# A change to a kernel

A Trainium2 kernel in raw Bass. Each change is traced through the code before it is run; then its result is given, and at the end why.

## The inputs

From the reference program:

~~~python
kernel_name = 'mk_gnn_preln_d1_gnn_r8_6732b0'
~~~

The reference program's inputs, by name, type and shape:

~~~text
x: float32 [12500, 256]
src: int32 [212500]
dst: int32 [212500]
edge_attr_128: float32 [212500, 128]
node_vec1: float32 [12500, 1]
node_vec1_n2: float32 [12500, 1]
L0_gnn_z_in: float32 [512, 256]
L0_gnn_z_out: float32 [512, 256]
L0_gnn_W_cent: float32 [1, 256]
L0_gnn_b_cent: float32 [256]
L0_gnn_W_vor: float32 [1, 256]
L0_gnn_b_vor: float32 [256]
L0_gnn_W_sum: float32 [128, 256]
L0_gnn_b_sum: float32 [256]
~~~

## The kernel

This version passes the check below. Parts that the changes do not touch are left out, as marked.

~~~python
from contextlib import ExitStack
import concourse.bass as bass
from concourse import mybir
ALU = mybir.AluOpType
AXIS = mybir.AxisListType
ACT = mybir.ActivationFunctionType
F32 = mybir.dt.float32
BF16 = mybir.dt.bfloat16
F16 = mybir.dt.float16
I32 = mybir.dt.int32
P = 128
TABLES = 0
QUAD = 4
LOAD_TILES = 5
EDGE_SLOTS = 6
NODE_P = 125
WIDE_P = 112
STORE_WINDOWS = 5
X_WINDOWS = 5
HEAD = 100
EPS = 1e-5
SEGMENT_QUADS = (25, 185, 130, 76)
ROW_GROUPS = (2, 2, 2, 2)
SORT_WINDOWS = 100
PIECE_SLOTS = 12
HOT_SLOTS = 9
PIECE_AHEAD = 3
PIECE_LAG = 5
PIECE_END = 6
ROWS_LOADED = 4
GROUPS_LOADED = 8
FOLD_LAG = (4, 6, 6, 2)
BANK_PIECES = (3, 3, 3, 1)
GATHERS = 15
GUEST_GATHERS = 18
GUEST_LEAD = 12
INDEX_RING = 8
INDEX_FIRST = 2
HOT_RING = 5
COUNT_RING = 4
LOAD_AHEAD = 4
ROW_SLOTS = 55
REST_STORE = 6
REST_LOAD = 10
MARK = 2.0 ** 18
COUNT_LAG = 3
TURN_LAG = 4
PRODUCT_LAG = 5
ADD_LAG = 7
Z_LAG = 9
BACK = 28
BACK_LAG = 25
COUNTED = 2
BUDGET = 5.3
BACKLOG = 2.0
BASE = (0.7, 1.2, 2.5)
COST = {"keys": (8.0, 0.0, 0.0), "totals": (0.33, 0.35, 0.0), "starts": (2.0, 0.0, 0.0), "lists": (8.0, 2.0, 0.0),
        "hist": (0.7, 1.0, 0.0), "stats": (0.62, 0.0, 0.0), "degrees": (2.0, 0.0, 0.0), "indegrees": (0.3, 0.0, 0.0),
        "clear": (0.0, 0.0, 2.5), "node": (2.3, 0.0, 1.3), "piece2": (0.75, 0.66, 0.0)}
def gnn_kernel(nc, x, src, dst, edge, cent, vor, z_in, z_out, w_cent, b_cent, w_vor, b_vor, w_sum, b_sum,
               tables, out):
    N, D = x.shape
    E, F = edge.shape
    DEG = z_in.shape[0]
    KZ = DEG // P
    FULL = E // P
    REST = E - FULL * P
    NT = FULL + (REST > 0)
    NQ = -(-NT // QUAD)
    NW = N // NODE_P
    SW = SORT_WINDOWS
    LOC = NODE_P
    ROW, SUM, KEY = F + 2, F + 1, F + 1
    NTP = NQ * QUAD
    NLOAD = FULL // LOAD_TILES
    assert N == NW * NODE_P and NODE_P <= P and NW <= P and F == P and NW == SW
    assert NT % QUAD == 1 and REST > 0 and FULL % LOAD_TILES == 0 and DEG % P == 0
    assert NW % X_WINDOWS == 0 and DEG <= 2048 and sum(SEGMENT_QUADS) == NQ and SW * QUAD <= 512
    NS = len(SEGMENT_QUADS)
    CLEARS = 5
    GUESTS = NW - ROW_SLOTS
    assert GUESTS <= ROW_SLOTS and GUESTS % X_WINDOWS == 0 and ROW_SLOTS % X_WINDOWS == 0 and X_WINDOWS == STORE_WINDOWS
    batches = ((0, GUESTS), (GUESTS, NW))
    REST_PARTS = GUESTS // X_WINDOWS
    X_ORDER = list(range(ROW_SLOTS // X_WINDOWS, NW // X_WINDOWS)) + list(range(REST_PARTS, ROW_SLOTS // X_WINDOWS)) + list(
        range(REST_PARTS))
    order = [i * X_WINDOWS + w for i in X_ORDER for w in range(X_WINDOWS)]
    x_quad = [SEGMENT_QUADS[0] + 4 + 2 * j if i >= REST_PARTS else NQ for j, i in enumerate(X_ORDER)]
    out_quad = [0] * REST_PARTS
    quad0 = [sum(SEGMENT_QUADS[:s]) for s in range(NS + 1)]
    def segment_of(q):
        return max(s for s in range(NS) if quad0[s] <= q)
    edges_in = [(quad0[s + 1] - quad0[s]) * QUAD * P if s + 1 < NS else E - quad0[s] * QUAD * P for s in range(NS)]
    assert max(edges_in) + P < MARK and all(q * QUAD % LOAD_TILES == 0 for q in quad0[:NS])
    rows_in = [P * g for g in ROW_GROUPS]
    GMAX = max(ROW_GROUPS)
    pieces = [edges_in[s] // rows_in[s] + SW for s in range(NS)]
    piece0 = [sum(pieces[:s]) for s in range(NS + 1)]
    CMAX = max(pieces)
    assert CMAX <= 512
    area = [nc.dram_tensor(f"sorted{s}", (edges_in[s] + rows_in[s], ROW), F32).ap() for s in range(NS)]
    def tiles(q):
        return range(min(QUAD, NT - q * QUAD))
    def scattered(slot, n):
        return sum(1 for c in range(min(n, FULL)) if c // LOAD_TILES % EDGE_SLOTS == slot)
    key_chunks = [(0, 0, HEAD), (0, HEAD, NTP // 2), (0, NTP // 2, NT), (1, 0, NTP // 2), (1, NTP // 2, NT)]
    KEYS = len(key_chunks)
    SRC_KEYS = 3
    assert HEAD >= SEGMENT_QUADS[0] * QUAD
    side = [[] for _ in range(NQ)]
    todo = {"totals": [(segment_of(h), ("totals", h, 0)) for h in range(quad0[1], NQ)],
            "piece": [(s, ("piece", s, c)) for s in range(NS - 1) for c in range(pieces[s])],
            "hist": [(0, ("hist", n, 0)) for n in range(NQ)] + [(0, ("indegrees", 0, 0))],
            "node": [x for b, (j0, j1) in enumerate(batches) for x in [(0, ("degrees", b, 0))]
                     + [(0, ("node", j, (j > j0) + 2 * (j < j1))) for j in range(j0, j1 + 1)]],
            "stats": [(0, ("stats", j, 0)) for j in range(NW)]}
    KEYS1 = quad0[1] + KEYS - SRC_KEYS
    STATS0 = quad0[1] + 40
    backlog = [0.0, 0.0, 0.0]
    def cost(item):
        return COST[f"piece{ROW_GROUPS[item[1]]}" if item[0] == "piece" else item[0]]
    def put(q, item):
        side[q].append(item)
        for e in range(3):
            backlog[e] += cost(item)[e]
    put(4, ("lists", 0, 0))
    for i in range(CLEARS):
        put(2 + 4 * i, ("clear", i, 0))
    for i in range(1, SRC_KEYS):
        put(3 * i - 1, ("keys", i, 0))
    for i in range(SRC_KEYS, KEYS):
        put(quad0[1] + i - SRC_KEYS, ("keys", i, 0))
    for s in range(1, NS):
        put(quad0[s] - 4, ("starts", s, 0))
        put(quad0[s] + PIECE_LAG + 1, ("lists", s, 0))
    backlog = [0.0, 0.0, 0.0]
    for q in range(2, NQ):
        s = segment_of(q)
        for e in range(3):
            backlog[e] = max(0.0, backlog[e] + BASE[e] - BUDGET)
        left = [x for x in todo["totals"] if x[0] == s + 1]
        if left and q >= quad0[s] + (6 if s == 0 else 10):
            for _ in range(min(-(-len(left) // max(1, quad0[s + 1] - 4 - q)), len(left))):
                put(q, todo["totals"].pop(0)[1])
        ready = max((o for o in range(NS - 1) if q >= quad0[o + 1] + PIECE_LAG), default=-1)
        left = [x for x in todo["piece"] if x[0] <= ready]
        if left:
            end = quad0[ready + 2] + PIECE_LAG if ready + 2 < NS else NQ + PIECE_END
            for _ in range(min(-(-len(left) // max(1, end - q)), len(left))):
                put(q, todo["piece"].pop(0)[1])
        for _ in range(2):
            j = NW - len(todo["stats"])
            if j < NW and q >= (STATS0 if j < GUESTS else max(x_quad[j // X_WINDOWS], STATS0) + 12):
                put(q, todo["stats"].pop(0)[1])
        for line in ("hist", "node"):
            while q >= KEYS1 and todo[line]:
                kind, b, part = todo[line][0][1]
                if kind == "degrees" and NW - len(todo["stats"]) < (GUESTS, NW)[b]:
                    break
                if max(backlog[e] + min(COST[kind][e], BUDGET) for e in range(3)) > BUDGET + BACKLOG:
                    break
                put(q, todo[line].pop(0)[1])
                if kind == "node" and part % 2 and b % X_WINDOWS == 0 and b <= GUESTS:
                    out_quad[b // X_WINDOWS - 1] = q + REST_STORE
                    x_quad[X_ORDER.index(b // X_WINDOWS - 1)] = q + REST_LOAD
                if kind in ("node", "degrees"):
                    break
    assert not todo["totals"] and not todo["stats"]
    after = [x[1] for kind in ("piece", "hist", "node") for x in todo[kind]]
    side_ahead = [side[q] for q in range(PIECE_AHEAD, NQ)]
    side_ahead = [sum(side[0:PIECE_AHEAD + 1], [])] + side_ahead[1:] + [after] + [[] for _ in range(PIECE_AHEAD - 1)]
    assert len(side_ahead) == NQ
    ahead = pieces[NS - 1] - SW
    tail_adds = sorted([(4 + w * (ahead + 20) // ROW_SLOTS if w < ROW_SLOTS
                         else ahead + BACK_LAG + (w - ROW_SLOTS) * (NW - BACK_LAG - 5) // GUESTS, "z_in", w) for w in range(NW)]
                       + [(ahead + ADD_LAG + w, "product", w) for w in range(NW)]
                       + [(ahead + Z_LAG + w, "z_out", w) for w in range(NW)])
    added = {(kind, w): n + 1 for n, (_, kind, w) in enumerate(tail_adds)}
    guests = [("z_in", w) for _, kind, w in tail_adds if kind == "z_in" and w >= ROW_SLOTS]
    others = [(kind, w) for _, kind, w in tail_adds if kind == "z_out" or kind == "z_in" and w < ROW_SLOTS]
    step_of = {(kind, w): at for at, kind, w in tail_adds}
    lead = {g: step_of[g] - ahead if n < GUEST_GATHERS else GUEST_LEAD for n, g in enumerate(guests)}
    z_order = sorted(guests + others, key=lambda g: (step_of[g] - lead.get(g, 0), g[0] == "z_out"))
    ring_of = {g: (ring, n, order_) for ring, order_ in enumerate((others, guests)) for n, g in enumerate(order_)}
    store_start = list(range(0, SW - STORE_WINDOWS + 1, STORE_WINDOWS)) + [SW - 2, SW]
    with ExitStack() as ctx:
        def sb(name, shape, dt=F32):
            return ctx.enter_context(nc.sbuf_tensor(name, shape, dt))
        def sem(name):
            return ctx.enter_context(nc.semaphore(name))
        base = sb("base", [P, ROW_SLOTS, D])
        acc = sb("acc", [P, SW, SUM])
        assert 6 * NTP <= ROW_SLOTS * D
        work = base[:, :, :].rearrange("p a b -> p (a b)")
        src_i = work[:, 0:NT].bitcast(I32)
        dst_i = work[:, NTP:NTP + NT].bitcast(I32)
        edge_ring = sb("edge_ring", [P, EDGE_SLOTS, LOAD_TILES, ROW])
        z_rows = edge_ring[:, :, :, :].rearrange("p a b f -> p (a b f)")[:, 0:GATHERS * D].rearrange("p (a n) -> p a n", n=D)
        edge_last = sb("edge_last", [P, ROW])
        key_f = sb("key_f", [P, NTP])
        src_w = sb("src_w", [P, NTP], BF16)
        hot_dh = sb("hot_dh", [P, COUNT_RING, 2, LOC, 2], BF16)
        hot_dl = sb("hot_dl", [P, COUNT_RING, 2, NW, 2], BF16)
        dst_parts = sb("dst_parts", [P, 2, NTP], BF16)
        gate_normed = sb("gate_normed", [P, 6 * D])
        gate = gate_normed[:, 0:4 * D].rearrange("p (b n) -> p b n", b=2)
        normed = gate_normed[:, 4 * D:6 * D].rearrange("p (b n) -> p b n", b=2)
        hot_w = sb("hot_w", [P, HOT_RING, 2, SW, 2], BF16)
        hot_t = sb("hot_t", [P, COUNT_RING, 2, SW, 2], BF16)
        z_places = ([z_rows[:, i, :] for i in range(GATHERS)],
                    [area_[:, i * D:(i + 1) * D] for area_ in (dst_parts[:, :, :].rearrange("p k t -> p (k t)").bitcast(F32),
                                                               key_f, gate_normed) for i in range(GUEST_GATHERS // 3)])
        ident = sb("ident", [P, P])
        before_b = sb("before_b", [P, P], BF16)
        after_b = sb("after_b", [P, P], BF16)
        unmark_b = sb("unmark_b", [P, P], BF16)
        ones_b = sb("ones_b", [P, P], BF16)
        ones_f = sb("ones_f", [P, 1])
        mark_col = sb("mark_col", [P, 1])
        zero_col = sb("zero_col", [P, 1])
        pid = sb("pid", [P, 1])
        valid = sb("valid", [P, 2])
        iota_h = sb("iota_h", [P, LOC, 2], BF16)
        iota_c = sb("iota_c", [P, CMAX], F16)
        junk = sb("junk", [P, QUAD, SW], BF16)
        pos_f = sb("pos_f", [P, 4, QUAD])
        pos_i = sb("pos_i", [P, INDEX_RING, QUAD], I32)
        counts = sb("counts", [P, max(SW * QUAD, CMAX)])
        upto = sb("upto", [P, max(SW * QUAD, CMAX)])
        start_of = sb("start_of", [P, 2, SW * QUAD])
        lists = sb("lists", [P, 5, SW])
        n_int = sb("n_int", [P, 2, SW], I32)
        cols = sb("cols", [P, 2])
        row_f = counts[:, 0:CMAX]
        step = upto[:, 0:CMAX]
        row_i = sb("row_i", [P, CMAX], I32)
        wkey = sb("wkey", [P, 2, CMAX])
        piece_ring = sb("piece_ring", [P, PIECE_SLOTS, GMAX, ROW])
        hot_n = sb("hot_n", [P, HOT_SLOTS, GMAX, LOC])
        sumT = hot_t[:, :, :, :, :].rearrange("p b g w t -> p (b g w t)").bitcast(F32)[:, 0:2 * LOC].rearrange("p (b n) -> p b n", b=2)
        vec_cols = sb("vec_cols", [P, 2, NW])
        rows_b = sb("rows_b", [P, 5, D])
        w_sb = sb("w_sb", [P, D])
        stats = sb("stats", [P, 2, 6])
        meanvar = sb("meanvar", [P, NW, 2])
        rstd = sb("rstd", [P, 3, NW])
        shift = sb("shift", [P, NW])
        deg_i = sb("deg_i", [P, NW], I32)
        out_i = sb("out_i", [P, NW], I32)
        fill = piece_ring[:, 0, :, :].rearrange("p k f -> p (k f)")
        iota_n = piece_ring[:, 1, :, :].rearrange("p k f -> p (k f)")[:, 0:P]
        bank = [ctx.enter_context(nc.psum_tensor(f"bank{i}", [P, 512], F32)) for i in range(8)]
        ps_rank = bank[0][:, 0:SW * QUAD]
        ps_total = bank[1]
        ps_piece = [[bank[2], bank[3]] if s == 0 else [bank[2], bank[3], bank[5]] for s in range(NS)]
        iota_ps = bank[4][:, 0:LOC]
        iota_pair = bank[4][:, P:P + LOC].bitcast(BF16).rearrange("p (n t) -> p n t", t=2)
        ps_in_count = bank[5][0:LOC, 0:NW]
        ps_sumT = bank[0:2]
        ps_y = bank[6:8]
        ps_gate = bank[7][0:NODE_P, 0:2 * D]
        s_src_in = sem("s_src_in")
        s_dst_in = sem("s_dst_in")
        s_const_in = sem("s_const_in")
        s_fill_out = sem("s_fill_out")
        s_edge = [sem(f"s_edge{i}") for i in range(EDGE_SLOTS)]
        s_edge_last = sem("s_edge_last")
        s_x = [sem(f"s_x{i}") for i in range(NW // X_WINDOWS)]
        s_scatter = [sem(f"s_scatter{i}") for i in range(EDGE_SLOTS)]
        s_scatter_last = sem("s_scatter_last")
        s_piece_in = [sem(f"s_piece_in{i}") for i in range(PIECE_SLOTS)]
        s_z_row = ([sem(f"s_z_row{i}") for i in range(GATHERS)], [sem(f"s_z_guest{i}") for i in range(GUEST_GATHERS)])
        s_out = [sem(f"s_out{i}") for i in range(REST_PARTS)]
        s_out_late = sem("s_out_late")
        s_guest = [sem(f"s_guest{i}") for i in range(REST_PARTS)]
        s_made = sem("s_made")
        s_cleared = sem("s_cleared")
        s_acc_clear = sem("s_acc_clear")
        s_keys = sem("s_keys")
        s_chain = sem("s_chain")
        s_hot_t = sem("s_hot_t")
        s_snap = sem("s_snap")
        s_sumT = sem("s_sumT")
        s_sumT_sb = sem("s_sumT_sb")
        s_total = sem("s_total")
        s_starts = sem("s_starts")
        s_list_row = sem("s_list_row")
        s_list_col = sem("s_list_col")
        s_step = sem("s_step")
        s_first_row = sem("s_first_row")
        s_first_taken = sem("s_first_taken")
        s_window_of = sem("s_window_of")
        s_lists = sem("s_lists")
        s_hot_w = sem("s_hot_w")
        s_rank = sem("s_rank")
        s_pos = sem("s_pos")
        s_based = sem("s_based")
        s_index = sem("s_index")
        s_row_key = sem("s_row_key")
        s_hot_n = sem("s_hot_n")
        s_piece = sem("s_piece")
        s_summed = sem("s_summed")
        s_hot = sem("s_hot")
        s_count = sem("s_count")
        s_mean = sem("s_mean")
        s_var = sem("s_var")
        s_root = sem("s_root")
        s_deg = sem("s_deg")
        s_in_deg = sem("s_in_deg")
        s_out_deg = sem("s_out_deg")
        s_pre = sem("s_pre")
        s_norm = sem("s_norm")
        s_gate = sem("s_gate")
        s_node = sem("s_node")
        s_y = sem("s_y")
        s_bias = sem("s_bias")
        s_y_bank = sem("s_y_bank")
        s_added = sem("s_added")
        def piece_sums(s, c):
            many = BANK_PIECES[s]
            place = c % many
            return ps_piece[s][c // many % len(ps_piece[s])][0:LOC, place * SUM:(place + 1) * SUM]
        def pieces_of_bank(s, c):
            many = BANK_PIECES[s]
            return min((c // many + 1) * many, pieces[s])
        def by_partition(ap):
            return ap.rearrange("(p w) d -> p w d", w=NW)
        def wait_scattered(eng, n):
            for slot in range(EDGE_SLOTS):
                if scattered(slot, n):
                    eng.wait_ge(s_scatter[slot], 16 * scattered(slot, n))
            if n > FULL:
                eng.wait_ge(s_scatter_last, 16)
        def loaded(engine, ap, top):
            return nc.values_load_multi_w_load_instructions(
                ap, engines=[engine], min_val=0, max_val=top,
                skip_runtime_bounds_check_because="the lists hold numbers that are clamped to this range when they are made")[1]
        class Rows:
            def __init__(self, eng, engine, s):
                self.eng, self.engine, self.s, self.values = eng, engine, s, []
            def load(self, c):
                eng, s = self.eng, self.s
                n = piece0[s] + c
                if c == 0:
                    eng.wait_ge(s_fill_out, 16 * NS)
                    wait_scattered(eng, min(quad0[s + 1] * QUAD, NT))
                    eng.wait_ge(s_lists, s + 1)
                if c % ROWS_LOADED == 0:
                    self.values = loaded(self.engine, row_i[32 * (s % 2):32 * (s % 2) + 1,
                                                            c:min(c + ROWS_LOADED, pieces[s])], edges_in[s])
                if n >= PIECE_SLOTS:
                    eng.wait_ge(s_piece, n - PIECE_SLOTS + 1)
                row = self.values[c % ROWS_LOADED]
                eng.dma_start(piece_ring[:, n % PIECE_SLOTS, 0:ROW_GROUPS[s], :].rearrange("p k f -> p (k f)"),
                              area[s][bass.ds(row, rows_in[s]), :].rearrange("(p k) f -> p (k f)", k=ROW_GROUPS[s])
                              ).then_inc(s_piece_in[n % PIECE_SLOTS], 16)
        block = ctx.enter_context(nc.Block())
        @block.sync
        def _(sp):
            sp.dma_start(src_i[:, 0:FULL], src[0:FULL * P].rearrange("(p t) -> p t", p=P)).then_inc(s_src_in, 16)
            def load_edges(g):
                if g >= EDGE_SLOTS:
                    sp.wait_ge(s_scatter[g % EDGE_SLOTS], 16 * LOAD_TILES * (g // EDGE_SLOTS))
                sp.dma_start(edge_ring[:, g % EDGE_SLOTS, :, 0:F],
                             edge[0:FULL * P, :].rearrange("(p t) f -> p t f", p=P)[
                                 :, g * LOAD_TILES:(g + 1) * LOAD_TILES, :]).then_inc(s_edge[g % EDGE_SLOTS], 16)
            load_edges(0)
            sp.dma_start(dst_i[:, 0:FULL], dst[0:FULL * P].rearrange("(p t) -> p t", p=P)).then_inc(s_dst_in, 16)
            for g in range(1, EDGE_SLOTS):
                load_edges(g)
            sp.wait_ge(s_cleared, 1)
            sp.dma_start(edge_last[0:REST, 0:F], edge[FULL * P:E, :]).then_inc(s_edge_last, 16)
            for s in range(NS):
                sp.dma_start(area[s][edges_in[s]:edges_in[s] + rows_in[s], :].rearrange("(p k) f -> p (k f)", p=P),
                             fill[:, 0:ROW_GROUPS[s] * ROW]).then_inc(s_fill_out, 16)
            for k, v in enumerate((cent, vor)):
                sp.dma_start(vec_cols[0:NODE_P, k, :], v.rearrange("(p w) o -> p (w o)", w=NW)).then_inc(s_const_in, 16)
            for k, v in enumerate((w_cent, w_vor, b_cent, b_vor, b_sum)):
                row = v if k < 2 else v.rearrange("(o d) -> o d", o=1)
                sp.dma_start(rows_b[:, k, :], row[0].partition_broadcast(P)).then_inc(s_const_in, 16)
            sp.dma_start(w_sb[:, :], w_sum).then_inc(s_const_in, 16)
            def x_windows(j):
                i = X_ORDER[j]
                w0, w1 = i * X_WINDOWS, (i + 1) * X_WINDOWS
                at = w0 % ROW_SLOTS
                if i < REST_PARTS:
                    sp.wait_ge(s_guest[i], 32)
                for p0, p1 in ((0, WIDE_P), (WIDE_P, NODE_P)):
                    sp.dma_start(base[p0:p1, at:at + X_WINDOWS, :], by_partition(x)[p0:p1, w0:w1, :]).then_inc(s_x[j], 16)
            def guests_out(i):
                w0 = ROW_SLOTS + i * X_WINDOWS
                sp.wait_ge(s_node, (i + 1) * X_WINDOWS)
                for p0, p1 in ((0, WIDE_P), (WIDE_P, NODE_P)):
                    sp.dma_start(by_partition(out)[p0:p1, w0:w0 + X_WINDOWS, :],
                                 base[p0:p1, i * X_WINDOWS:(i + 1) * X_WINDOWS, :]).then_inc(s_guest[i], 16)
            def guests_in(i):
                w0 = ROW_SLOTS + i * X_WINDOWS
                sp.wait_ge(s_out[i], 32)
                for p0, p1 in ((0, WIDE_P), (WIDE_P, NODE_P)):
                    sp.dma_start(base[p0:p1, i * X_WINDOWS:(i + 1) * X_WINDOWS, :],
                                 by_partition(out)[p0:p1, w0:w0 + X_WINDOWS, :]).then_inc(s_guest[i], 16)
            rows = [Rows(sp, mybir.EngineType.SP, s) for s in range(NS)]
            for q in range(NQ):
                for g in range(EDGE_SLOTS, NLOAD):
                    if -(-(g - EDGE_SLOTS + 1) * LOAD_TILES // QUAD) + LOAD_AHEAD == q:
                        load_edges(g)
                if q == x_quad[0]:
                    sp.wait_ge(s_keys, KEYS)
                for j, at in enumerate(x_quad):
                    if at == q:
# ... lines 411 to 414 left out
                for what, s, i in side_ahead[q]:
                    if what == "piece":
                        rows[s].load(i)
            for c in range(pieces[NS - 1]):
                rows[NS - 1].load(c)
                i, left = divmod(c - ahead - BACK, X_WINDOWS)
                if left == 0 and 0 <= i < REST_PARTS:
# ... lines 422 to 426 left out
        def _(pool):
# ... lines 428 to 436 left out
            for q in range(NQ):
                pool.wait_ge(s_index, q + 1)
                for t in tiles(q):
# ... lines 440 to 442 left out
                    if c < FULL:
# ... lines 444 to 446 left out
                        g.indirect_dma_start(rows, bass.IndirectOffsetOnAxis(index, 0), edge_ring[:, slot, at, :],
                                             None).then_inc(s_scatter[slot], 16)
                    else:
                        pool.wait_ge(s_row_key, NLOAD + 1)
                        g.indirect_dma_start(rows, bass.IndirectOffsetOnAxis(index[0:REST, :], 0),
# ... lines 452 to 467 left out
        def _(dve):
            v = nc.vector
            chained = [0]
            def mark(ins):
                chained[0] += 1
                ins.then_inc(s_chain, 1)
                return chained[0]
            def need(count):
                dve.wait_ge(s_chain, count)
            def link(ins):
                need(mark(ins))
# ... lines 479 to 500 left out
            dve.wait_ge(s_made, 3)
            link(v.tensor_copy(bank[4][:, P:P + LOC], iota_h[:, :, :].rearrange("p n t -> p (n t)").bitcast(F32)))
            link(v.tensor_scalar(valid[:, 0:1], pid[:, :], float(REST), None, ALU.is_lt))
            link(v.tensor_scalar(valid[:, 1:2], valid[:, 0:1], -1.0, None, ALU.add))
# ... lines 505 to 529 left out
            def hot_tiles(to, keys_, h, n):
                part = keys_[:, h * QUAD:(h + 1) * QUAD].rearrange("p (g t) -> p g t", g=2)
                return v.tensor_tensor(to, part.unsqueeze(2).to_broadcast([P, 2, n, 2]),
                                       iota_pair[:, 0:n, :].unsqueeze(1).to_broadcast([P, 2, n, 2]), ALU.is_equal)
            def totals(h):
                if h >= COUNT_RING:
                    dve.wait_ge(s_total, h - COUNT_RING + 1)
                hot_tiles(hot_t[:, h % COUNT_RING, :, :, :], src_w, h, SW).then_inc(s_hot_t, 1)
            def by_window(ap):
                return ap.rearrange("p (g w t) -> p w g t", g=2, t=2)
            def starts(s):
                dve.wait_ge(s_total, quad0[s + 1])
                if s >= 2:
                    dve.wait_ge(s_rank, quad0[s - 1] + 1)
                many = counts[:, 0:SW * QUAD]
                v.tensor_copy(many.rearrange("p (w g t) -> p w g t", g=2, t=2),
                              by_window(ps_total[:, 0:SW * QUAD])).then_inc(s_snap, 1)
                dve.wait_ge(s_snap, s + 1)
                link(v.tensor_tensor_scan(upto[:, 0:SW * QUAD], ones_f[:, 0:1].to_broadcast([P, SW * QUAD]),
                                           many, 0.0, ALU.mult, ALU.add))
                v.tensor_tensor(start_of[:, s % 2, :], upto[:, 0:SW * QUAD], many, ALU.subtract).then_inc(s_starts, 1)
                dve.wait_ge(s_starts, s + 1)
            def make_lists(s):
                b = s % 2
                C = pieces[s]
# ... lines 555 to 574 left out
                if s >= 2:
                    dve.wait_ge(s_summed, piece0[s - 1])
                at = slice(32 * b, 32 * b + 1)
                v.tensor_scalar(row_i[at, 0:C], row_f[at, 0:C], float(edges_in[s]), None, ALU.min).then_inc(s_first_taken, 1)
# ... lines 579 to 582 left out
            def piece(s, c):
                n = piece0[s] + c
                if c == 0:
                    dve.wait_ge(s_lists, s + 1)
                dve.wait_ge(s_piece_in[n % PIECE_SLOTS], 16 * (n // PIECE_SLOTS + 1))
                if n >= HOT_SLOTS:
                    dve.wait_ge(s_piece, n - HOT_SLOTS + 1)
                G = ROW_GROUPS[s]
                v.scalar_tensor_tensor(out=hot_n[:, n % HOT_SLOTS, 0:G, :],
                                       in0=iota_ps.unsqueeze(1).to_broadcast([P, G, LOC]),
                                       scalar=wkey[:, s % 2, c:c + 1],
                                       in1=piece_ring[:, n % PIECE_SLOTS, 0:G, KEY:ROW].to_broadcast([P, G, LOC]),
                                       op0=ALU.add, op1=ALU.is_equal).then_inc(s_hot_n, 1)
                lag = FOLD_LAG[s]
                if c >= lag:
                    fold(s, c - lag)
# ... lines 599 to 602 left out
            def fold(s, c):
                n = piece0[s] + c
                if n == 0:
                    dve.wait_ge(s_acc_clear, CLEARS)
                if c % GROUPS_LOADED == 0:
                    groups[:] = loaded(mybir.EngineType.DVE, row_i[64 + 32 * (s % 2):65 + 32 * (s % 2),
                                                                   c:min(c + GROUPS_LOADED, pieces[s])], SW - 1)
                dve.wait_ge(s_piece, piece0[s] + pieces_of_bank(s, c))
                if n > 0:
                    dve.wait_ge(s_summed, n)
                to = acc[0:LOC, bass.ds(groups[c % GROUPS_LOADED], 1), :].rearrange("p o f -> p (o f)")
                v.tensor_tensor(to, piece_sums(s, c), to, ALU.add).then_inc(s_summed, 1)
            def hist(h):
                b = h % COUNT_RING
                if h >= COUNT_RING:
                    dve.wait_ge(s_count, h - COUNT_RING + 1)
                hot_tiles(hot_dl[:, b, :, :, :], dst_parts[:, 1, :], h, NW)
                hot_tiles(hot_dh[:, b, :, :, :], dst_parts[:, 0, :], h, LOC).then_inc(s_hot, 1)
            def indegrees():
                dve.wait_ge(s_count, NQ)
                v.tensor_scalar(deg_i[0:LOC, :], ps_in_count, DEG - 1.0, None, ALU.min).then_inc(s_in_deg, 1)
            def stat(w):
                if w % X_WINDOWS == 0:
                    dve.wait_ge(s_x[w // X_WINDOWS], 32)
                if w >= 2:
                    dve.wait_ge(s_mean, w - 1)
                link(v.bn_stats(stats[0:NODE_P, w % 2, :], base[0:NODE_P, order[w] % ROW_SLOTS, :]))
                v.bn_aggr(meanvar[0:NODE_P, w, :], stats[0:NODE_P, w % 2, :]).then_inc(s_mean, 1)
                if w + 1 in (GUESTS, NW):
                    w0 = 0 if w < GUESTS else GUESTS
                    dve.wait_ge(s_mean, w + 1)
                    v.tensor_scalar(rstd[0:NODE_P, 0, w0:w + 1], meanvar[0:NODE_P, w0:w + 1, 1], EPS, None,
                                    ALU.add).then_inc(s_var, 1)
            def degrees(b):
                ws = slice(*batches[b])
                dve.wait_ge(s_root, b + 1)
                link(v.reciprocal(rstd[0:NODE_P, 2, ws], rstd[0:NODE_P, 1, ws]))
                v.scalar_tensor_tensor(out=shift[0:NODE_P, ws], in0=meanvar[0:NODE_P, ws, 0], scalar=-1.0,
                                       in1=rstd[0:NODE_P, 2, ws], op0=ALU.mult, op1=ALU.mult).then_inc(s_deg, 1)
                dve.wait_ge(s_const_in, 16 * 8)
            def node_args(w):
                b = w % 2
                if w >= 2:
                    dve.wait_ge(s_node, w - 1)
                for k in range(2):
                    last = v.scalar_tensor_tensor(out=gate[0:NODE_P, b, k * D:(k + 1) * D], in0=rows_b[0:NODE_P, k, :],
                                                  scalar=vec_cols[0:NODE_P, k, order[w]:order[w] + 1], in1=rows_b[0:NODE_P, 2 + k, :],
                                                  op0=ALU.mult, op1=ALU.add)
                    if k == 0:
                        yield
                last.then_inc(s_pre, 1)
                yield
            def node_sum(w):
                b = w % 2
                row = base[0:NODE_P, order[w] % ROW_SLOTS, :]
                dve.wait_ge(s_norm, w + 1)
                m = mark(v.tensor_tensor(row, row, normed[0:NODE_P, b, :], ALU.add))
# ... lines 660 to 667 left out
            def node(w, parts):
                works = ([node_args(w)] if parts >= 2 else []) + ([node_sum(w - 1)] if parts % 2 else [])
                while works:
                    works = [x for x in works if next(x, "done") != "done"]
            def count_out(i):
                w0, w1 = i * COUNTED, (i + 1) * COUNTED
                dve.wait_ge(s_summed, piece0[NS - 1] + ahead + w1)
                v.tensor_scalar(out_i[0:NODE_P, w0:w1], acc[0:NODE_P, w0:w1, F], DEG - 1.0, None,
                                ALU.min).then_inc(s_out_deg, 1)
            def add_to_row(kind, w):
                row = base[0:NODE_P, w % ROW_SLOTS, :]
                if w >= ROW_SLOTS:
                    dve.wait_ge(s_guest[(w - ROW_SLOTS) // X_WINDOWS], 64)
                before = [added[kind_, w] for kind_ in ("z_in", "product", "z_out") if added[kind_, w] < added[kind, w]]
                if before:
                    dve.wait_ge(s_added, max(before))
                if kind == "product":
                    dve.wait_ge(s_y, w + 1)
                    last = v.tensor_tensor(row, ps_y[w % 2][0:NODE_P, 0:D], row, ALU.add)
                else:
                    ring, n, _ = ring_of[kind, w]
                    places = z_places[ring]
# ... lines 690 to 692 left out
            def hot_rows(q):
                if q >= HOT_RING:
                    dve.wait_ge(s_based, q - HOT_RING + 1)
                hot_tiles(hot_w[:, q % HOT_RING, :, :, :], src_w, q, SW).then_inc(s_hot_w, 1)
            def index(q):
                dve.wait_ge(s_pos, q + 1)
                if q >= INDEX_RING:
                    c0 = (q - INDEX_RING) * QUAD
                    for load in sorted({c // LOAD_TILES for c in range(c0, c0 + QUAD)}):
                        dve.wait_ge(s_scatter[load % EDGE_SLOTS], 16 * LOAD_TILES * (load // EDGE_SLOTS + 1))
                v.tensor_copy(pos_i[:, q % INDEX_RING, :], pos_f[:, q % 4, :]).then_inc(s_index, 1)
# ... lines 704 to 709 left out
            for q in range(NQ):
# ... lines 711 to 714 left out
                if q == NQ - 1:
                    index(q - 1)
                    index(q)
                for what, s, i in side[q] + (after if q == NQ - 1 else []):
                    if what == "keys":
                        keys(s)
# ... lines 721 to 740 left out
            dve.wait_ge(s_node, NW)
            for c in range(pieces[NS - 1] + Z_LAG):
                if c < pieces[NS - 1]:
                    piece(NS - 1, c)
                i, late = divmod(c - ahead - COUNT_LAG - COUNTED + 1, COUNTED)
                if late == 0 and 0 <= i < NW // COUNTED:
# ... lines 747 to 751 left out
        def _(act):
# ... lines 753 to 756 left out
            def positions(q):
                act.wait_ge(s_rank, q + 1)
                if q >= 4:
                    act.wait_ge(s_index, q - 3)
                act.wait_ge(s_pos, q)
                part = ps_rank.rearrange("p (g w t) -> p g w t", g=2, t=2)
                for t in range(QUAD):
                    last = a.activation(junk[:, t, :], part[:, t // 2, :, t % 2], ACT.Relu, bias=mark_col[:, :],
                                        accum_out=pos_f[:, q % 4, t:t + 1])
                last.then_inc(s_pos, 1)
            def row_keys(g):
                act.wait_ge(s_keys, 1 if (g + 1) * LOAD_TILES <= HEAD else SRC_KEYS)
                act.wait_ge(s_edge[g % EDGE_SLOTS], 16 * (g // EDGE_SLOTS + 1))
                a.activation(edge_ring[:, g % EDGE_SLOTS, :, KEY], key_f[:, g * LOAD_TILES:(g + 1) * LOAD_TILES],
                             ACT.Copy).then_inc(s_row_key, 1)
            def copy_sum(n):
                act.wait_ge(s_sumT, n + 1)
                if n >= 2:
                    act.wait_ge(s_y, n - 1)
                a.activation(sumT[:, n % 2, :], ps_sumT[n % 2][:, 0:LOC], ACT.Copy).then_inc(s_sumT_sb, 1)
            def store(i):
                w0, w1 = store_start[i:i + 2]
                at = w0 % ROW_SLOTS
                act.wait_ge(s_added, max(added["z_out", w] for w in range(w0, w1)))
                for p0, p1 in ((0, WIDE_P), (WIDE_P, NODE_P)):
                    act.dma_start(by_partition(out)[p0:p1, w0:w1, :], base[p0:p1, at:at + w1 - w0, :]).then_inc(
                        s_out[i] if i < REST_PARTS else s_out_late, 16)
            row_keys(0)
            row_keys(1)
            for q in range(NQ):
                positions(q)
                for g in range(2, NLOAD):
                    if max(0, -(-g * LOAD_TILES // QUAD) - 1) == q:
                        row_keys(g)
                if q == NQ - 2:
                    act.wait_ge(s_edge_last, 16)
                    a.activation(edge_last[:, KEY:ROW], key_f[:, FULL:NT], ACT.Copy).then_inc(s_row_key, 1)
                for what, s, i in side[q] + (after if q == NQ - 1 else []):
                    if what == "degrees":
                        ws = slice(*batches[s])
                        act.wait_ge(s_var, s + 1)
                        a.activation(rstd[0:NODE_P, 1, ws], rstd[0:NODE_P, 0, ws], ACT.Sqrt).then_inc(s_root, 1)
                    elif what == "clear":
                        n = SW // CLEARS
                        a.activation(acc[:, s * n:(s + 1) * n, :].rearrange("p w n -> p (w n)"),
                                     zero_col[:, :].to_broadcast([P, n * SUM]), ACT.Copy).then_inc(s_acc_clear, 1)
                    elif what == "node" and i >= 2:
                        b, w = s % 2, s
                        if s in (0, GUESTS):
                            act.wait_ge(s_deg, 1 if s == 0 else 2)
                        if s >= 2:
                            act.wait_ge(s_node, s - 1)
                        a.activation(normed[0:NODE_P, b, :], base[0:NODE_P, order[w] % ROW_SLOTS, :], ACT.Relu, bias=shift[0:NODE_P, w:w + 1],
                                     scale=rstd[0:NODE_P, 2, w:w + 1]).then_inc(s_norm, 1)
                        act.wait_ge(s_pre, s + 1)
                        if s >= 1:
                            act.wait_ge(s_node, s)
                        a.activation(ps_gate, gate[0:NODE_P, b, :], ACT.Sigmoid).then_inc(s_gate, 1)
            def bias(w):
                act.wait_ge(s_summed, piece0[NS - 1] + ahead + w + 1)
                if w == 0:
                    act.wait_ge(s_y_bank, 1)
                elif w >= 2:
                    act.wait_ge(s_added, added["product", w - 2])
                a.activation(ps_y[w % 2][0:NODE_P, 0:D], rows_b[0:NODE_P, 4, :], ACT.Identity,
                             scale=acc[0:NODE_P, w, F:SUM]).then_inc(s_bias, 1)
            for w in range(NW):
                bias(w)
                copy_sum(w)
                stored = w - (Z_LAG - TURN_LAG + 1)
                if stored in store_start[1:]:
                    store(store_start.index(stored) - 1)
            for i in range(len(store_start) - 1):
                if store_start[i + 1] > NW - 1 - (Z_LAG - TURN_LAG + 1):
                    store(i)
        @block.tensor
        def _(pe):
            t_ = nc.tensor
            def add_totals(h, hot):
                s = segment_of(h)
                if h == quad0[s] and s > 0:
                    pe.wait_ge(s_lists, s)
                    pe.wait_ge(s_snap, s)
                return t_.matmul(ps_total[:, 0:SW * QUAD], ones_b[:, :], hot.rearrange("p g w t -> p (g w t)"),
                                 start=(h == quad0[s]), stop=(h == quad0[s + 1] - 1))
            def totals(h):
                pe.wait_ge(s_hot_t, h + 1)
                add_totals(h, hot_t[:, h % COUNT_RING, :, :, :]).then_inc(s_total, 1)
            def make_lists(s):
                C = pieces[s]
                pe.wait_ge(s_list_row, s + 1)
                pe.wait_ge(s_snap, s + 1)
                t_.matmul(ps_total[0:SW, 0:1], lists[0:1, 2, :], ones_f[0:1, 0:1], start=True, stop=True)
                t_.matmul(ps_total[0:SW, 1:2], lists[0:1, 4, :], ones_f[0:1, 0:1], start=True,
                          stop=True).then_inc(s_list_col, 1)
                pe.wait_ge(s_step, s + 1)
                t_.matmul(ps_total[:, 0:C], cols[0:SW, 1:2].to_broadcast([SW, P]), step[0:SW, 0:C], start=True,
                          stop=True).then_inc(s_first_row, 1)
                pe.wait_ge(s_first_taken, s + 1)
                t_.matmul(ps_total[:, 0:C], ones_f[0:SW, 0:1].to_broadcast([SW, P]), step[0:SW, 0:C], start=True,
                          stop=True).then_inc(s_window_of, 1)
            def rank(q):
                s = segment_of(q)
                if q == quad0[s]:
                    pe.wait_ge(s_starts, s + 1)
                    t_.matmul(ps_rank, ident[:, :], start_of[:, s % 2, :].rearrange("p (w g t) -> p g w t", g=2, t=2),
                              start=True, stop=True)
                pe.wait_ge(s_hot_w, q + 1)
                hot = hot_w[:, q % HOT_RING, :, :, :].rearrange("p g w t -> p (g w t)")
                t_.matmul(ps_rank, before_b[:, :], hot, start=False, stop=True,
                          skip_group_check=True).then_inc(s_rank, 1)
            def rebase(q):
                pe.wait_ge(s_pos, q + 1)
                hot = hot_w[:, q % HOT_RING, :, :, :].rearrange("p g w t -> p (g w t)")
                t_.matmul(ps_rank, after_b[:, :], hot, start=False, stop=False, skip_group_check=True)
                t_.matmul(ps_rank, unmark_b[:, :], hot, start=False, stop=True, skip_group_check=True).then_inc(s_based, 1)
            def piece(s, c):
                n = piece0[s] + c
                many, banks = BANK_PIECES[s], len(ps_piece[s])
                pe.wait_ge(s_hot_n, n + 1)
                if c % many == 0:
                    if c >= many * banks:
                        pe.wait_ge(s_summed, n - many * (banks - 1))
                    elif s > 0:
                        pe.wait_ge(s_summed, piece0[s])
                    if s == 1 and c == 0:
                        pe.wait_ge(s_in_deg, 1)
                to = piece_sums(s, c)
                for k in range(ROW_GROUPS[s]):
                    last = t_.matmul(to, hot_n[:, n % HOT_SLOTS, k, :], piece_ring[:, n % PIECE_SLOTS, k, 0:SUM], start=(k == 0),
                                     stop=(k == ROW_GROUPS[s] - 1))
                last.then_inc(s_piece, 1)
            def turn(w):
                pe.wait_ge(s_summed, piece0[NS - 1] + ahead + w + 1)
                if w >= 2:
                    pe.wait_ge(s_sumT_sb, w - 1)
                t_.matmul(ps_sumT[w % 2][:, 0:LOC], acc[0:NODE_P, w, 0:F], ident[0:NODE_P, 0:LOC],
                          start=True, stop=True).then_inc(s_sumT, 1)
            def product(n):
                if n == 0:
                    pe.wait_ge(s_in_deg, 1)
                    pe.wait_ge(s_node, NW)
                pe.wait_ge(s_sumT_sb, n + 1)
                pe.wait_ge(s_bias, n + 1)
                t_.matmul(ps_y[n % 2][0:NODE_P, 0:D], sumT[:, n % 2, :], w_sb[:, :], start=False, stop=True,
                          skip_group_check=True).then_inc(s_y, 1)
            def count(h):
                b = h % COUNT_RING
                pe.wait_ge(s_hot, h + 1)
                for t in tiles(h):
                    last = t_.matmul(ps_in_count, hot_dh[:, b, t // 2, :, t % 2], hot_dl[:, b, t // 2, :, t % 2],
                                     start=(h == 0 and t == 0), stop=(h == NQ - 1 and t == len(tiles(h)) - 1))
                last.then_inc(s_count, 1)
            for h in range(quad0[1]):
                totals(h)
            for q in range(NQ):
                rank(q)
                for what, s, i in side[q] + (after if q == NQ - 1 else []):
                    if what == "totals":
                        totals(s)
                    elif what == "lists":
                        make_lists(s)
                    elif what == "hist":
                        count(s)
                    elif what == "piece":
                        piece(s, i)
                rebase(q)
            pe.wait_ge(s_in_deg, 1)
            pe.wait_ge(s_node, NW)
            for b in range(2):
                last = t_.matmul(ps_y[b][0:NODE_P, 0:D], ident[:, 0:NODE_P], rows_b[:, 4, :], start=True, stop=True)
            last.then_inc(s_y_bank, 1)
            for c in range(pieces[NS - 1] + PRODUCT_LAG):
                if c < pieces[NS - 1]:
                    piece(NS - 1, c)
                if c >= ahead + PRODUCT_LAG:
                    product(c - ahead - PRODUCT_LAG)
                if ahead + TURN_LAG <= c < pieces[NS - 1] + TURN_LAG:
                    turn(c - ahead - TURN_LAG)
_INS = ['x', 'src', 'dst', 'edge_attr_128', 'node_vec1', 'node_vec1_n2', 'L0_gnn_z_in', 'L0_gnn_z_out',
        'L0_gnn_W_cent', 'L0_gnn_b_cent', 'L0_gnn_W_vor', 'L0_gnn_b_vor', 'L0_gnn_W_sum', 'L0_gnn_b_sum']
def kernel(**inputs):
    import numpy as _np
    import concourse.bacc as _bacc
    from concourse import mybir as _mybir
    from concourse.bass_utils import run_bass_kernel_spmd as _run
    nc = _bacc.Bacc("TRN2", target_bir_lowering=False, num_devices=1)
    arrays, aps = {}, {}
    for name in _INS:
        a = _np.ascontiguousarray(inputs[name])
        arrays[f"in_{name}_dram"] = a
        aps[name] = nc.dram_tensor(f"in_{name}_dram", a.shape, _mybir.dt.from_np(a.dtype), kind="ExternalInput").ap()
    n, d = inputs['x'].shape
    f = inputs['edge_attr_128'].shape[1]
    out = nc.dram_tensor("out_0_dram", (n, d), _mybir.dt.float32, kind="ExternalOutput").ap()
    tables = [nc.dram_tensor(f"table{t}", (n // NODE_P * P, f), _mybir.dt.float32).ap() for t in range(TABLES)]
    gnn_kernel(nc, aps['x'], aps['src'], aps['dst'], aps['edge_attr_128'], aps['node_vec1_n2'], aps['node_vec1'],
               aps['L0_gnn_z_in'], aps['L0_gnn_z_out'], aps['L0_gnn_W_cent'], aps['L0_gnn_b_cent'],
               aps['L0_gnn_W_vor'], aps['L0_gnn_b_vor'], aps['L0_gnn_W_sum'], aps['L0_gnn_b_sum'], tables, out)
    r = _run(nc, [arrays], core_ids=[0])
    return r.results[0]["out_0_dram"]
~~~

## The check

Each version is built for the chip and then run in the instruction-level simulator with its race detector on. The run must end, and the outputs must be finite and agree with the reference within bounds. A version can fail by a data race, a semaphore race, a deadlock, NaN or inf, wrong values, a read of memory that it has not written, or a refusal by the build. The simulator fills memory that was never written with NaN and refuses most reads of bytes that still belong to an earlier tile.

## Change 1, to the kernel above

~~~diff
--- before.py
+++ after.py
@@ -22,14 +22,14 @@
 SEGMENT_QUADS = (25, 185, 130, 76)
 ROW_GROUPS = (2, 2, 2, 2)
 SORT_WINDOWS = 100
-PIECE_SLOTS = 12
-HOT_SLOTS = 9
+PIECE_SLOTS = 14
+HOT_SLOTS = 12
 PIECE_AHEAD = 3
 PIECE_LAG = 5
 PIECE_END = 6
 ROWS_LOADED = 4
 GROUPS_LOADED = 8
-FOLD_LAG = (4, 6, 6, 2)
+FOLD_LAG = (6, 9, 9, 2)
 BANK_PIECES = (3, 3, 3, 1)
 GATHERS = 15
 GUEST_GATHERS = 18
@@ -39,7 +39,7 @@
 HOT_RING = 5
 COUNT_RING = 4
 LOAD_AHEAD = 4
-ROW_SLOTS = 55
+ROW_SLOTS = 50
 REST_STORE = 6
 REST_LOAD = 10
 MARK = 2.0 ** 18
@@ -252,7 +252,7 @@
         bank = [ctx.enter_context(nc.psum_tensor(f"bank{i}", [P, 512], F32)) for i in range(8)]
         ps_rank = bank[0][:, 0:SW * QUAD]
         ps_total = bank[1]
-        ps_piece = [[bank[2], bank[3]] if s == 0 else [bank[2], bank[3], bank[5]] for s in range(NS)]
+        ps_piece = [[bank[2], bank[3]] + ([bank[5]] if s > 0 else []) + ([bank[6]] if s < NS - 1 else []) for s in range(NS)]
         iota_ps = bank[4][:, 0:LOC]
         iota_pair = bank[4][:, P:P + LOC].bitcast(BF16).rearrange("p (n t) -> p n t", t=2)
         ps_in_count = bank[5][0:LOC, 0:NW]
@@ -923,6 +923,7 @@
                 rebase(q)
             pe.wait_ge(s_in_deg, 1)
             pe.wait_ge(s_node, NW)
+            pe.wait_ge(s_summed, piece0[NS - 1])
             for b in range(2):
                 last = t_.matmul(ps_y[b][0:NODE_P, 0:D], ident[:, 0:NODE_P], rows_b[:, 4, :], start=True, stop=True)
             last.then_inc(s_y_bank, 1)
~~~

### Trace

1. Hunks in order:
- Constants: `PIECE_SLOTS` 12→14 (`piece_ring`, `s_piece_in`), `HOT_SLOTS` 9→12 (`hot_n`), `FOLD_LAG` (4,6,6,2)→(6,9,9,2).
- `ROW_SLOTS` 55→50: `base`, `GUESTS` 45→50, `REST_PARTS` 9→10, `X_ORDER`, `order`, `s_out`, `s_guest`, tail steps.
- `ps_piece`: segment 0 uses banks 2,3,6; segments 1 and 2 use 2,3,5,6; segment 3 uses 2,3,5.
- PE: a wait for `s_summed >= piece0[3]` before the `ps_y` identity matmuls.

2. Space. The bank limit on `ps_gate` and the 6*D guest places are consistent with D=256. `base` shrinks 5*256*4 = 5120 B. `piece_ring` grows 2*2*130*4 = 2080 B and `hot_n` 3*2*125*4 = 3000 B, so 5080 B. The net is 40 B less. Four semaphores are added; the printed list stays near 150. NQ=416, NTP=1664, and 6*1664=9984 <= 12800, so the assert on `work` holds. 50 is a multiple of 5, and `GUESTS <= ROW_SLOTS` is 50 <= 50.

3. Does the window permutation still hold? `X_ORDER` = 10..19, an empty middle range, 0..9. Windows 50..99 land in slots 0..49. `guests_out(i)` waits `s_node >= 5(i+1)` and stores slots 5i..5i+4 as windows 50+5i; these are order[5i..]. `x_windows` for i<10 waits `s_guest[i] >= 32` before overwriting. Node 50 with part 1 sets `out_quad[9]` and `x_quad[19]`; batch 1's node 50 has part 2 and does not reset them. `b <= GUESTS` covers exactly ten groups.

4. Can statistics remain unscheduled, tripping `assert not ... todo["stats"]`? Statistics 0..49 start at q=65, two per quad, ending near 90. Nodes then share DVE with hist, about one per two quads until about q=160, then about one per quad; node 50 falls near 172. The last x load comes 10 quads later, and its statistics 12 after that, near 195. The second batch ends near 260, well before 416. `stat` at w=49 and w=99 makes ranges 0..49 and 50..99, matching both `batches`; ACT's `s in (0, GUESTS)` waits `s_deg` 2 at 50.

5. Bank reuse. Segment 0, c=9: the bank held pieces 0..2, and the wait is n-3*2 = 3 folds. Segment 1, c=12: n-9 gives three folds past `piece0[1]`. Segment starts wait for all earlier folds. `fold` waits for `pieces_of_bank`, so DVE reads a bank only once PE has finished it. Bank 5 follows `s_in_deg` at segment 1. These lines close the collision question.

6. Do the longer lags deadlock? Lag 9, four banks: PE piece c needs folds through c-10; DVE did fold c-10 in piece c-1, before the hot tile of c. Lag 6, three banks: PE needs folds through c-7, also done in piece c-1. DVE fold c-9 waits at most for c-6 pieces. The hot slot waits `s_piece >= n-11`, and SP waits n-13; both match the ring sizes. The flush at a segment's end is left out in `piece`; only its use of `lag` matters and it cannot be read.

7. Bank 6 against the tail. `ps_y[0]` is bank 6, and segment 2's folds read it. Without a line, the start=True matmul could overwrite or collide; the Trainium skill's PSUM page makes any two engines on one bank and quadrant an error. The added wait demands all folds below `piece0[3]`. It cannot hang: `piece(3,0)` already demanded the same count, and those folds need no later PE work. Bank 6 is absent from segment 3. ACT's `bias(0)` waits `s_y_bank`, incremented by the later of the two matmuls, and matmuls complete in order. `ps_gate` is bank 7, unaffected.

8. Tail with ten guest groups. E gives about 250 pieces in segment 3, ahead about 150. SP calls `guests_in(i)` at c'=28+5i, i=9 at 73 < 100. It waits `s_out[i]`: windows 5i..5i+4, z_out through c'=13+5i, stored by ACT after w=11+5i, whose needs reach only DVE c'=16+5i. The first guest z_in is at 25+7i: 25 for i=0, 88 for i=9. DVE at 25 blocks on `s_guest` 64, while SP reaches 28 needing only piece 14. No cycle.

9. Guest gathers. Guest n>=18 has key 13+1.4n; its slot's former user is added near 1.4n-0.2, earlier. The other ring's order goes by step. Last guest z_in is at 25+68=93, before its product at 106. The slot-reuse lines of `add_to_row` are partly left out.

10. Store boundaries: windows 45..49 use slots 45..49, 50 starts at slot 0, 95 at 45, 98 at 48; none wraps. `s_out[i]` for i<10 counts 32 each, the rest go to `s_out_late`.

11. `make_lists(s)` reuses `row_i` after `s_summed >= piece0[s-1]`, so longer lags do not expose the group numbers.

12. No fault was found. The riskiest access is the identity matmul into bank 6 after segment 2's folds, closed by `pe.wait_ge(s_summed, piece0[NS - 1])`. The remaining doubt lies in the left-out lines and the space margin. The forecast is a pass.

Verdict before the run: it passes the check (chance of passing: 87 in 100).

### Result

The version passed the check. It also gave the right result on a Trainium2 chip.

## Why change 1 passed

A near version failed with a data race:

~~~text
PsumBankConflict: PSUM bank conflict (core 0): DVE READ(bank6) and the earlier PE WRITE(bank6) both use PSUM bank 6, partitions 0-31, and nothing orders them: the earlier instruction is PE instruction #5306 and engine DVE is only synchronized with PE instructions through #5303.
Prior Instruction I-55511 :  PE Matmult wait:S[s_node]>=100 out=[dt.float32@bank6_set:[[512, 125], [1, 256]]] in=[dt.float32@rows_b_set+1024:[[1280, 128], [1, 256]], dt.float32@ident_set:[[128, 128], [1, 125]]] start_tensor_calc=True stop_tensor_calc=True tile_size=(128, 128) tile_position=(0, 0) 
[cut]
~~~

From that version to this one:

~~~diff
--- before.py
+++ after.py
@@ -924,4 +924,5 @@
             pe.wait_ge(s_in_deg, 1)
             pe.wait_ge(s_node, NW)
+            pe.wait_ge(s_summed, piece0[NS - 1])
             for b in range(2):
                 last = t_.matmul(ps_y[b][0:NODE_P, 0:D], ident[:, 0:NODE_P], rows_b[:, 4, :], start=True, stop=True)
~~~

The riskiest change puts bank 6, which is also `ps_y[0]`, into `ps_piece` for segments 0 to 2. Segment 2's last folds on DVE read bank 6 through `piece_sums`. After its quad loop, PE writes the same bank with the identity matmuls into `ps_y[b]`. The older waits, `s_in_deg` and `s_node >= NW`, do not cover these last folds. The line that keeps it right is `pe.wait_ge(s_summed, piece0[NS - 1])`, since each fold increments `s_summed`.

The near version lacks only that line. Its message names a PE Matmult waiting on `S[s_node]>=100`, which reads `rows_b` and `ident` and writes bank 6. It races a DVE read of bank 6, and DVE is synchronized only through PE #5303 against the write's #5306. The message cuts off the DVE side, but the read must be a fold: the other DVE read of bank 6, the product in `add_to_row`, waits for `s_y`, which PE increments only after that write. The earlier kernel had no bank 6 in `ps_piece`, so it needed no such wait.

The deciding rule comes from the message and the PSUM skill page: two engines must not use one bank and quadrant unordered. Elsewhere the rings hold by count: with four banks PE needs folds through c-10, which lag 9 performs in piece c-1. With three banks it needs c-7, which lag 6 performs there too.

The trace in hindsight. The forecast was right. Step 7 decided it, naming both the hazard and the closing wait.

One reason in step 7 does not suffice alone: "`piece(3,0)` already demanded the same count". On PE that piece is issued in the later loop, after the identity matmuls. The new wait cannot hang because segment 2's folds need only pieces that PE issued earlier.

Recounting confirms the net 40 B saving, the four added semaphores, ahead = 150, and the tail steps 73 and 88. Step 4's quads "near 172", "near 195" and "near 260" are estimates; the run settles only that the schedule builds. Steps 6 and 9 rested partly on the left-out flush and on `add_to_row`. The pass settles the space doubt.

To carry over. When a PSUM bank is lent to an earlier phase, find the next phase's first write to that bank and check that what it waits for covers the last reader, not only its own phase's inputs. Then recount ring depth against consumer lag for each bank count.
